# A change to a kernel

A Trainium2 kernel in raw Bass. Each change is traced through the code before it is run; then its result is given, and at the end why.

## The inputs

From the reference program:

~~~python
kernel_name = 'mk_decoder_preln_d2_seqx_r8_8f3ab1'
~~~

The reference program's inputs, by name, type and shape:

~~~text
x: float32 [32, 128, 128]
ctx_1024: float32 [32, 77, 128]
L0_attn_W_attn: float32 [128, 384]
L0_attn_b_attn: float32 [384]
L0_attn_W_proj: float32 [128, 128]
L0_attn_b_proj: float32 [128]
L0_xattn_ln1_w: float32 [128]
L0_xattn_ln1_b: float32 [128]
L0_xattn_ln2_w: float32 [128]
L0_xattn_ln2_b: float32 [128]
L0_xattn_Wq: float32 [128, 1024]
L0_xattn_Wkv: float32 [128, 2048]
L0_xattn_Wo: float32 [1024, 128]
L0_ffn_w_gate: float32 [384, 128]
L0_ffn_w_up: float32 [384, 128]
L0_ffn_w_down: float32 [128, 384]
L1_attn_w_qkv: float32 [384, 128]
L1_attn_w_out: float32 [128, 128]
L1_attn_b_out: float32 [128]
L1_xattn_Wq: float32 [128, 128]
L1_xattn_bq: float32 [128]
L1_xattn_Wkv: float32 [128, 256]
L1_xattn_bkv: float32 [256]
L1_xattn_Wproj: float32 [128, 128]
L1_xattn_bproj: float32 [128]
L1_ffn_gate_w: float32 [64, 128]
L1_ffn_gate_bias: float32 [64]
L1_ffn_eg_w: float32 [64, 64, 128]
L1_ffn_eu_w: float32 [64, 64, 128]
L1_ffn_ed_w: float32 [64, 128, 64]
L1_ffn_sg_w: float32 [128, 128]
L1_ffn_su_w: float32 [128, 128]
L1_ffn_sd_w: float32 [128, 128]
~~~

## The kernel

This version passes the check below. Parts that the changes do not touch are left out, as marked.

~~~python
from contextlib import ExitStack
import concourse.bass as bass
import numpy as np
from concourse import mybir
F32 = mybir.dt.float32
BF16 = mybir.dt.bfloat16
F32R = mybir.dt.float32r
I16 = mybir.dt.int16
U16 = mybir.dt.uint16
ALU = mybir.AluOpType
ACT = mybir.ActivationFunctionType
AX = mybir.AxisListType
B, T, C, L = 32, 128, 128, 77
H, D = 16, 8
HC, NC = 4, 4
# ... lines 16 to 18 left out
MASKED = -1e30
class Names:
    pass
def wait(engine, semaphore, value):
    if isinstance(semaphore, Count):
        semaphore, value = semaphore.semaphore, value + semaphore.before
    if not isinstance(value, int) or value > 0:
        engine.wait_ge(semaphore, value)
# ... lines 27 to 38 left out
        self.keys, self.cross, self.first_value, self.split_weights = keys, cross, first_value, split_weights
# ... lines 40 to 68 left out
        self.semaphore, self.before = semaphore, before
# ... lines 70 to 86 left out
        self.packed = count("packed", 48 * B)
# ... lines 88 to 91 left out
        self.scores = count("scores", NC * B)
# ... lines 93 to 95 left out
        self.scores_t = count("scores_t", NC * B)
# ... lines 97 to 107 left out
        self.measured = count("measured", B)
SLOTS = 4
RING = 3
FIRST, SECOND = slice(0, B // 2), slice(B // 2, B)
EARLY, REST = slice(0, 8), slice(8, B)
# ... lines 113 to 132 left out
def attention_tensor(pe, nc, m, a, tail=None, in_gap=None):
# ... lines 134 to 166 left out
    def scores(a, b, u, c):
# ... lines 168 to 174 left out
        nc.tensor.matmul(bank.rearrange("p (h k) -> p h k", h=HC), a.queries(b, c)[0:DATA], a.keys_of_heads(b, c)[0:DATA],
                         start=a.mask is None, stop=True)\
            .then_inc(s.scores.semaphore, 1)
# ... lines 178 to 183 left out
    def scores_t(a, b, u, c):
# ... lines 185 to 192 left out
        last.then_inc(s.scores_t.semaphore, 1)
# ... lines 194 to 213 left out
    def project_out(a, b):
        wait(pe, a.s.heads_s, b + 1)
        nc.tensor.matmul(m.back[:, 128:256], m.ot[:], a.wo, start=True, stop=True).then_inc(a.s.projected_out.semaphore, 1)
    def body(b, u):
        before, front = place(a, b - 1), place(a, b - u % 2 + a.ahead)
# ... lines 219 to 266 left out
    def run():
        front(4, 0, 0)
        for b in range(2):
            for c in range(NC):
                scores(a, b, b, c)
            wait(pe, a.s.max_s, b)
            transpose_maxima(a, b, 6)
        front(6, 1, 2)
        scores(a, 2, 2, 0)
        scores_t(a, 0, 0, 0)
        over_sequences(body)
    if a.earlier is None and a.paired:
        return opening, run
    if a.earlier is None:
# ... lines 281 to 293 left out
        scores(a, 2, 2, 0)
        pe.wait_ge(m.s.sloped, 16 * SLOTS + 16)
        scores_t(a, 0, 0, 0)
    over_sequences(body)
    if a.later is None:
# ... lines 299 to 307 stand in the diff
        wait(act, a.s.transposed, q + 2)
        wait(act, a.s.valued, q)
        if a.cross:
            nc.scalar.copy(m.ct[:, 0:2 * a.columns].rearrange("p (k t) -> p k t", k=2),
                           m.asked[:, 0:256].rearrange("p (k t) -> p k t", k=2)[:, :, 0:a.columns])
        nc.scalar.copy(m.xt[:], m.front[:, 0:256]).then_inc(a.s.inputs_t.semaphore, 2)
    def query(a, q, high):
# ... lines 315 to 317 left out
        else:
            wait(act, a.s.keyed, q + 2)
            wait(act, a.s.packed, 48 * q)
# ... lines 321 to 332 left out
    def exponentials(a, b, c):
        s, j = a.s, NC * b + c
        wait(act, s.scores_t, j + 1)
        wait(act, s.weighted, j - NC + 1)
        nc.scalar.activation(m.pt[0:a.keys, c, :, :].rearrange("p h t -> p (h t)"), m.flip[c % 2][0:a.keys, :],
                             ACT.Exp).then_inc(s.exped.semaphore, 1)
    def copy_sums(a, b):
        wait(act, a.s.weighted, NC * b + NC)
        wait(act, a.s.sums_t, b)
        nc.scalar.copy(m.ys[:], m.mixed[:]).then_inc(a.s.sums_s.semaphore, 1)
    def copy_heads(a, b):
# ... lines 344 to 346 left out
        nc.scalar.activation(m.ot[:], m.back[:, 0:128], ACT.Identity, bias=extra, scale=1.0).then_inc(a.s.heads_s.semaphore, 1)
    def body(b, u):
        before, front = place(a, b - 1), place(a, b - u % 2 + a.ahead)
# ... lines 350 to 378 left out
        root_scalar(act, nc, m, m.s, 10, at=EARLY)
# ... lines 380 to 384 left out
        root_scalar(act, nc, m, m.s, 11, at=REST)
# ... lines 386 to 409 left out
def attention_vector(dve, nc, m, a, link, rest_statistics=None, rest_norms=None, tail=None, in_gap=None):
    def normalise(a, q):
        wait(dve, a.s.transposed, q)
        for k in range(2):
            last = nc.vector.tensor_scalar(m.xn[:, k, :], tok(m.x, q + k), one(m.rstd, q + k), one(m.shift, q + k),
                                           ALU.mult, ALU.add)
        last.then_inc(a.s.normed.semaphore, 2)
# ... lines 417 to 422 left out
    def maxima(a, b, c):
        s, j = a.s, NC * b + c
        wait(dve, s.scores, j + 1)
# ... lines 426 to 430 left out
    def heads_out(a, b):
# ... lines 432 to 435 left out
        nc.vector.reciprocal(m.rs[:].unsqueeze(2), sums[:, :, SUM:SUM + 1]).then_inc(s.recips.semaphore, 1)
        wait(dve, s.recips, b + 1)
        nc.vector.tensor_tensor(m.o[:].rearrange("p (h d) -> p h d", d=D), sums[:, :, 0:D],
                                m.rs[:].unsqueeze(2).broadcast_to([128, H, D]), ALU.mult).then_inc(s.heads_out.semaphore, 1)
    def update(a, b):
        wait(dve, a.s.projected_out, b + 1)
        wait(dve, a.s.based, b + 1)
        nc.vector.tensor_tensor(tok(m.x, b), m.back[:, 128:256], tok(m.x, b), ALU.add)\
            .then_inc(a.s.updated.semaphore, 1)
    def statistics(a, b):
        wait(dve, a.s.updated, b + 1)
        nc.vector.bn_stats(m.stats[:, b, :] if isinstance(b, int) else
                           m.stats[:, bass.ds(b, 1), :].rearrange("p a k -> p (a k)"), tok(m.x, b))\
            .then_inc(a.s.measured.semaphore, 1)
# ... lines 450 to 454 left out
    def body(b, u):
        for c in range(NC):
# ... lines 457 to 463 left out
            if c == 1 and a.later is not None and isinstance(b, int) and b == B - a.ahead - 4:
                wait(dve, a.s.measured, B // 2)
# ... lines 466 to 468 left out
            if c == 1 and a.earlier is not None and isinstance(b, int) and b == 1:
                wait(dve, a.earlier.s.measured, B)
# ... lines 471 to 485 left out
    def opening(n):
        if n == 2:
            dve.wait_ge(m.fs.measured, 8)
# ... lines 489 to 496 left out
    def run():
        dve.wait_ge(m.fs.measured, B)
        variances(nc, m, m.s, link, m.stats, at=REST)
# ... lines 500 to 503 left out
        norms(nc, m, m.s, link, 11, m.stats, m.rstd, m.shift, at=REST)
# ... lines 505 to 534 left out
    if a.later is None:
# ... lines 536 to 542 left out
        wait(dve, a.s.measured, B)
def attention_pool(pool, nc, m, a, fill_later=None, tail=None):
# ... lines 545 to 599 left out
def attention_sync(sp, m, a, load_context=None, load_experts=None, load_more=None):
    def save(a, places, v):
        for src, rows, part in places:
            view = src[:] if src in (m.q_lo, m.k_lo) else src[:].bitcast(F32)
            sp.dma_start(rows[v, :, PART * part:PART * part + PART].rearrange("j r c t -> (r c) j t"),
                         view[:, 0:rows.shape[-1]]).then_inc(a.s.packed.semaphore, 16)
# ... lines 606 to 617 left out
    def load_rows(a, b):
        s, u, v = a.s, b % SLOTS, b // 2 % 2
        wait(sp, s.packed, 96 * (b // 2) + 96)
        wait(sp, s.scores_t, NC * (b - SLOTS) + NC)
        at = 128 * (b % 2)
# ... lines 623 to 627 left out
    def load_pair(a, p):
        s = a.s
        wait(sp, s.packed, 96 * p + 96)
        wait(sp, s.scores_t, NC * 2 * (p - RING + 1))
# ... lines 632 to 689 left out
    at = slice(k * 128, k * 128 + 128) if isinstance(k, int) else bass.ds(k * 128, 128)
# ... lines 691 to 707 left out
        self.scores = sem(f"{stage}_scores")
# ... lines 709 to 722 left out
        self.measured = sem(f"{stage}_measured")
# ... lines 724 to 736 left out
def wide_tensor(pe, nc, m, s, first):
# ... lines 738 to 749 left out
    def transpose_inputs(p, v, k, asked):
        pe.wait_ge(s.latents, 2 * p + 1)
        pe.wait_ge(s.contexts, 2 * p + 1)
        wait(pe, s.queries, asked)
        for part in range(2):
            last = nc.tensor.transpose(m.ask[:, 128 * part:128 * part + 128], m.kv[:, v, k, part, :], m.ident[:])
        last.then_inc(s.transposed, 1)
# ... lines 757 to 765 left out
    def scores(p, v, n):
# ... lines 767 to 777 left out
        for part in range(2):
# ... lines 779 to 790 left out
        for part in range(2):
# ... lines 792 to 805 left out
    def transpose_output(p, asked):
        pe.wait_ge(s.out_s, p + 1)
        wait(pe, s.queries, asked)
        for k in range(2):
            last = nc.tensor.transpose(m.ask[:, 128 * k:128 * k + 128], m.y[:, 128 * k:128 * k + 128], m.ident[:])
        last.then_inc(s.out_t, 1)
# ... lines 812 to 837 left out
    def tail(b, c):
# ... lines 839 to 856 left out
    def second_scores():
        scores(0, 0, 1)
    def run():
        pe.wait_ge(s.weight_lows, 8)
        pe.wait_ge(m.s.zeros, 6)
        over_pairs(body)
        weigh(PAIRS - 1, 1, STEPS - 1)
        project_out(PAIRS - 1, 1, XC - 1)
        transpose_output(PAIRS - 1, 0)
    return tail, second_scores, run
def wide_scalar(act, nc, m, s):
    def copy_inputs(p, v, k):
        act.wait_ge(s.transposed, 2 * p + k + 1)
        wait(act, s.scores, STEPS * (p - 1))
        nc.scalar.copy(m.kvt_hi[:, v, k, :], m.ask[:, 0:128])
        nc.scalar.copy(m.kvt[:, v, k, :], m.ask[:, 0:256]).then_inc(s.inputs_t, 1)
# ... lines 873 to 890 left out
    def copy_output(p):
        act.wait_ge(s.projected_out, XC * p + XC)
        wait(act, s.out_t, p)
        nc.scalar.copy(m.y[:], m.out[:, 0:256]).then_inc(s.out_s, 1)
# ... lines 895 to 917 left out
    def tail(b, c):
# ... lines 919 to 931 left out
    def first_exponentials(n):
        exponentials(0, 0, n)
    def run():
        over_pairs(body)
        copy_heads(PAIRS - 1, 1, XC - 1)
        copy_output(PAIRS - 1)
    return tail, first_exponentials, run
def wide_vector(dve, nc, m, s, first, link):
# ... lines 940 to 945 left out
    def normalise(p, i):
        k, b = i // 2, 2 * p + i // 2
        if i == 0:
            wait(dve, s.latents, 2 * p - 1)
            wait(dve, s.contexts, 2 * p - 1)
        if i % 2 == 0:
            last = nc.vector.tensor_scalar(m.xn[:, k, :], tok(m.x, b), one(m.rstd, b), one(m.shift, b), ALU.mult, ALU.add)
        else:
            last = nc.vector.tensor_scalar(m.cs[0:L, k, :], tok(m.ctx, b)[0:L], one(m.crstd, b, L),
                                           one(m.cshift, b, L), ALU.mult, ALU.add)
        last.then_inc(s.normed, 1)
# ... lines 957 to 981 left out
    def update(p):
        dve.wait_ge(s.out_t, p + 1)
        x = two(m.x, 2 * p)
        nc.vector.tensor_tensor(x, m.ask[:, 0:256], x, ALU.add).then_inc(s.updated, 1)
# ... lines 986 to 1041 left out
    def tail(b, c):
# ... lines 1043 to 1070 left out
    def run():
# ... lines 1072 to 1085 left out
def wide_pool(pool, nc, m, s, first):
# ... lines 1087 to 1096 left out
    def inputs(p, v, step):
# ... lines 1098 to 1115 left out
        else:
            pool.wait_ge(s.inputs_t, 2 * p + 2)
            nc.gpsimd.tensor_tensor(m.kvt_lo[:, v, :, :], m.kvt[:, v, :, 0:T], m.kvt_hi[:, v, :, :].bitcast(F32),
                                    ALU.subtract).then_inc(s.inputs_lo, 1)
# ... lines 1120 to 1125 left out
    def tail(b):
        if b == 27:
            wait(pool, first.packed, 48 * B)
            nc.gpsimd.memset(m.kv[:, :, :, 1, :], 0.0).then_inc(m.s.zeros, 1)
            pool.wait_ge(m.s.affine_in, 16 * 4)
        if b == 28:
            pool.wait_ge(m.s.zeros, 5)
            inputs(0, 0, 0)
        if b == 29:
            inputs(0, 0, 1)
        if b == 31:
            inputs(0, 0, 4)
    def run():
        wait(pool, first.scores_t, NC * B)
        inputs(0, 0, 2)
        inputs(0, 0, 3)
        wait(pool, first.weighted, NC * B)
        nc.gpsimd.memset(m.pw[:, :, :, KW:256], 0.0).then_inc(m.s.zeros, 1)
        probabilities(0, 0, 0)
        probabilities(0, 0, 1)
        over_pairs(body)
    return tail, run
FI, FT = 384, 3
GB = 4
G = B // GB
QW, QN = GB * T, G
QMAX, WQMAX, QBLOCK = 32767.0, 7.0, 32
MAGIC = 1.5 * 2.0 ** 23
class FeedForwardSemaphores:
    def __init__(self, sem, stage):
# ... lines 1156 to 1173 left out
        self.hidden = sem(f"{stage}_hidden")
        self.hidden_out = sem(f"{stage}_hidden_out")
        self.updated = sem(f"{stage}_updated")
        self.measured = sem(f"{stage}_measured")
(SX, IX, SU, FU, SG, FG, S2, F2, SO, FO) = range(10)
QUANTISE_STEPS = 16
def quantise_weights(dve, nc, m, n):
    w, at, count = (m.wug, 0, 2 * FT * C // QBLOCK) if n < 8 else (m.wdn, 24, FI // QBLOCK)
    flat, blocks = w[:], w[:].rearrange("p (n k) -> p n k", k=QBLOCK)
# ... lines 1183 to 1207 left out
def ffn_vector(dve, nc, m, s, link, opening):
# ... lines 1209 to 1222 left out
    def round_inputs(g):
# ... lines 1224 to 1231 left out
        nc.vector.tensor_scalar(rows, rows, col(IX), MAGIC, ALU.mult, ALU.add).then_inc(s.input_sums, 1)
# ... lines 1233 to 1252 left out
    def gated(n):
        dve.wait_ge(s.rounded_sigmoids, n + 1)
        nc.vector.tensor_tensor(block(m.gate, n), m.g16[:, n % 3, :], m.u16[:, n % 2, :], ALU.mult).then_inc(s.products, 1)
# ... lines 1256 to 1268 left out
    def hidden(n):
        dve.wait_ge(s.sums, n + 1)
        dve.wait_ge(s.ups, n + 1)
        nc.vector.scalar_tensor_tensor(block(m.gate, n), block(m.gate, n), MAGIC, block(m.up16, n),
                                       ALU.subtract, ALU.mult).then_inc(s.products, 1)
# ... lines 1274 to 1282 left out
    def round_hidden(n):
        dve.wait_ge(s.sums, G + n + 1)
        wait(dve, s.hidden_out, n - 1)
        nc.vector.tensor_scalar(m.sig[:, n % 2, :], block(m.gate, n), MAGIC, None, ALU.subtract).then_inc(s.hidden, 1)
    def update(n):
        dve.wait_ge(s.hidden_out, n + 1)
        x = block_x(m, n)
        nc.vector.scalar_tensor_tensor(x, m.bank[n % 4][:], col(SO), x, ALU.mult, ALU.add).then_inc(s.updated, 1)
    def statistics(n):
        dve.wait_ge(s.updated, n + 1)
        for b in range(GB * n, GB * n + GB):
            nc.vector.bn_stats(m.stats[:, b, :], tok(m.x, b)).then_inc(s.measured, 1)
# ... lines 1295 to 1305 left out
def ffn_scalar(act, nc, m, s):
    col = lambda k: m.scal[:, k:k + 1]
    def copy_inputs(g):
        act.wait_ge(s.transposed, g + 1)
        wait(act, s.projected, 2 * FT * (g - 1))
        nc.scalar.activation(m.rqt[:, g % 2, :], m.bank[6][:], ACT.Identity, bias=m.magic[:, 1:2]).then_inc(s.rounded_t, 1)
    def copies(g):
        for t in range(2 * FT):
            act.wait_ge(s.projected, 2 * FT * g + t + 1)
            at = g * BW + t % FT * QW
            nc.scalar.copy((m.up if t < FT else m.gate)[:, at:at + QW], m.bank[t][:]).then_inc(s.copied, 1)
            if t == 2 and g + 1 < G:
                copy_inputs(g + 1)
    def round_gate(n):
        wait(act, s.products, n - 2)
        nc.scalar.activation(m.g16[:, n % 3, :], block(m.gate, n), ACT.Identity, scale=col(FG)).then_inc(s.gates, 1)
    def sigmoid(n):
        act.wait_ge(s.gates, n + 1)
        wait(act, s.rounded_sigmoids, n - 1)
        nc.scalar.activation(m.sig[:, n % 2, :], m.g16[:, n % 3, :], ACT.Sigmoid, scale=col(SG)).then_inc(s.sigmoids, 1)
    def round_up(n):
        nc.scalar.activation(block(m.up16, n), block(m.up, n), ACT.Identity, scale=col(FU)).then_inc(s.ups, 1)
    def rounding_sum(n, k):
        nc.scalar.activation(block(m.gate, n), block(m.gate, n), ACT.Identity, bias=m.magic[:, 0:1], scale=col(k))\
# ... lines 1330 to 1366 left out
def ffn_tensor(pe, nc, m, s, opening):
# ... lines 1368 to 1375 left out
    def transpose_inputs(g):
        pe.wait_ge(s.input_sums, g + 1)
        wait(pe, s.rounded_t, g)
        for q in range(GB):
            last = nc.tensor.transpose(m.bank[6][:, q * 128:q * 128 + 128], m.rq[:, g % 2, q * 128:q * 128 + 128],
                                       m.ident[:])
        last.then_inc(s.transposed, 1)
# ... lines 1383 to 1395 left out
    def down(n):
        pe.wait_ge(s.hidden, n + 1)
# ... lines 1398 to 1412 left out
E, EK, EG, EGK = 64, 6, 8, 4
NT = E // 2 + 1
LAG = 3
SHARES = 4
class ExpertSemaphores:
    def __init__(self, sem, stage):
# ... lines 1419 to 1421 left out
        self.x_hi = sem(f"{stage}_x_hi")
        self.x_lo = sem(f"{stage}_x_lo")
        self.logits = sem(f"{stage}_logits")
        self.scores = sem(f"{stage}_scores")
# ... lines 1426 to 1430 left out
        self.share_in = [sem(f"{stage}_share_in{k}") for k in range(SHARES)]
# ... lines 1432 to 1440 left out
def moe_tensor(pe, nc, m, s):
    def transpose_inputs(g):
        pe.wait_ge(s.normed, g + 1)
        for q in range(GB):
            last = nc.tensor.transpose(m.misc[:, q * 128:q * 128 + 128], m.xg[:, q, :], m.ident[:])
        last.then_inc(s.x_t, 1)
    def logits(g):
        pe.wait_ge(s.x_f, g + 1)
        for q in range(GB):
            last = nc.tensor.matmul(m.misc[:, q * E:q * E + E], m.xf[:, q * 128:q * 128 + 128],
                                    m.gate_w[:], start=True, stop=True)
        last.then_inc(s.logits, 1)
    def transpose_shares(g):
        pe.wait_ge(m.s.route, ROUTE_STEPS * (g + 1))
        for q in range(GB // 2):
            last = nc.tensor.transpose(m.misc[:, q * 128:q * 128 + 128], m.w[:, q * 128:q * 128 + 128], m.ident[:])
        last.then_inc(s.shares_t, 1)
    def three(bank, w_hi, w_lo, x_hi, x_lo, first=True, last=True):
# ... lines 1459 to 1473 stand in the diff
    def project_down(g, k):
        n, tile = NT * g + k, slice(128 * k, 128 * k + 128)
        if k == 0:
            wait(pe, s.out_s, g)
        pe.wait_ge(s.los, n + 1)
        three(m.out_bank[:], m.w_hi[:, 2, tile], m.w_lo[:, 2, tile], m.h_hi[:, k % 3, :], m.h_lo[:, k % 3, :],
              first=k == 0, last=k == NT - 1).then_inc(s.downed, 1)
    def transpose_output(g):
        pe.wait_ge(s.out_s, g + 1)
        for q in range(GB):
            last = nc.tensor.transpose(m.misc[:, q * 128:q * 128 + 128], m.yt[:, q * 128:q * 128 + 128],
                                       m.ident[:])
        last.then_inc(s.out_t, 1)
# ... lines 1487 to 1493 stand in the diff
                project_down(g - 1, k - LAG + NT)
            if k == 5 and before:
# ... lines 1496 to 1498 left out
                transpose_inputs(g + 1)
            if k == 9 and after:
# ... lines 1501 to 1513 stand in the diff
    body(0, 0)
    body(1, 1)
    with engine.Fori(1, G // 2 - 1) as i:
        body(2 * i, 0)
        body(2 * i + 1, 1)
    body(G - 2, 0)
    body(G - 1, 1)
def moe_scalar(act, nc, m, s):
    def copy_inputs(g):
        act.wait_ge(s.x_t, g + 1)
        wait(act, s.x_lo, g)
        nc.scalar.copy(m.xf[:], m.misc[:]).then_inc(s.x_f, 1)
    def routing_scores(g):
        act.wait_ge(s.logits, g + 1)
        nc.scalar.activation(m.sg[:], m.misc[:, 0:GB * E], ACT.Sigmoid).then_inc(s.scores, 1)
    def copy_shares(g):
        act.wait_ge(s.shares_t, g + 1)
        wait(act, s.rows_saved, 32 * g)
        nc.scalar.copy(m.share_t[:], m.misc[:, 0:256]).then_inc(s.shares, 1)
# ... lines 1533 to 1538 left out
    def high_part(g, u, k):
        n = NT * g + k
        act.wait_ge(s.hiddens, n + 1)
        wait(act, s.downed, n - 2)
        nc.scalar.copy(m.h_hi[:, k % 3, :], m.h[:, (k + u) % 2, :]).then_inc(s.his, 1)
    def copy_output(g):
        act.wait_ge(s.downed, NT * (g + 1))
        nc.scalar.copy(m.yt[:], m.out_bank[:]).then_inc(s.out_s, 1)
    def body(g, u):
        before, after = group_exists(g - 1), group_exists(g + 1)
        for k in range(NT):
# ... lines 1550 to 1552 left out
            if k > 1:
                high_part(g, u, k - 2)
            elif before:
                high_part(g - 1, 1 - u, NT - 2 + k)
            if k == 7 and after:
                copy_inputs(g + 1)
            if k == 9 and after:
# ... lines 1560 to 1574 stand in the diff
            b = GB * g + q
            last = nc.vector.tensor_scalar(m.xg[:, q, :], tok(m.x, b), one(m.rstd, b), one(m.shift, b),
                                           ALU.mult, ALU.add)
# ... lines 1578 to 1584 stand in the diff
    def route(g, n):
        at = ROUTE_STEPS * g + n
        wait(dve, m.s.route, at)
        if n == 0:
            dve.wait_ge(s.scores, g + 1)
# ... lines 1590 to 1641 left out
        last.then_inc(m.s.route, 1)
# ... lines 1643 to 1649 left out
    def hidden(g, u, k):
        n = NT * g + k
        dve.wait_ge(s.products, n + 1)
        wait(dve, s.los, n - 1)
        here = (k + u) % 2
        if k < NT - 1:
            dve.wait_ge(s.share_in[k % SHARES], 16 * ((NT - 1) // SHARES * g + k // SHARES + 1))
            nc.vector.tensor_tensor(m.h[:, here, :], m.share_b[:, k % SHARES, :], m.h1[here][:], ALU.mult)\
                .then_inc(s.hiddens, 1)
        else:
            nc.vector.tensor_copy(m.h[:, here, :], m.h1[here][:]).then_inc(s.hiddens, 1)
    def update(g):
        dve.wait_ge(s.out_t, g + 1)
        for q in range(GB):
            x = tok(m.x, GB * g + q)
            nc.vector.tensor_tensor(x, m.misc[:, q * 128:q * 128 + 128], x, ALU.add)\
                .then_inc(s.updated, 1)
    def body(g, u):
        before, after = group_exists(g - 1), group_exists(g + 1)
        for k in range(NT):
# ... lines 1670 to 1674 left out
            if k == 2 and after:
                normalise(g + 1)
            if k == 6 and before:
                update(g - 1)
            if k == 8 and after:
# ... lines 1680 to 1697 stand in the diff
        pool.wait_ge(s.his, n + 1)
        nc.gpsimd.tensor_tensor(m.h_lo[:, k % 3, :], m.h[:, (k + u) % 2, :],
                                m.h_hi[:, k % 3, :].bitcast(F32), ALU.subtract).then_inc(s.los, 1)
    def body(g, u):
        for k in range(NT):
            if k > 0:
                low_part(g, u, k - 1)
            elif group_exists(g - 1):
# ... lines 1706 to 1715 stand in the diff
            sp.dma_start(m.share_rows[u].rearrange("e (p k t) -> k e p t", k=2, t=T)[k],
                         m.share_t[E * k:E * k + E, :]).then_inc(s.rows_saved, 16)
# ... lines 1718 to 1723 stand in the diff
    def store(g):
        sp.wait_ge(s.updated, GB * g + GB)
        first = g * GB if isinstance(g, int) else None
        dst = out[first:first + GB] if isinstance(g, int) else out[bass.ds(g * GB, GB)]
        src = x_view[:, first:first + GB, :] if isinstance(g, int) else x_view[:, bass.ds(g * GB, GB), :]
# ... lines 1729 to 1744 left out
def inverse_root(nc, m, s, link, n, value, out, p, at=slice(0, B)):
# ... lines 1746 to 1753 left out
def variances(nc, m, s, link, stats, p=128, at=slice(0, B)):
    st, t0, t1, var = stats[0:p, at], m.t0[0:p, at], m.t1[0:p, at], m.var[0:p, at]
    link(nc.vector.tensor_tensor(t0, st[:, :, 1], st[:, :, 4], ALU.subtract))
    link(nc.vector.tensor_tensor(t0, t0, t0, ALU.mult))
    link(nc.vector.tensor_tensor(t1, st[:, :, 2], st[:, :, 5], ALU.add))
    link(nc.vector.tensor_scalar(t1, t1, 1.0 / C, None, ALU.mult))
    link(nc.vector.scalar_tensor_tensor(var, t0, 0.25, t1, ALU.mult, ALU.add))
    nc.vector.tensor_scalar(m.vare[0:p, at], var, EPS, None, ALU.add).then_inc(s.to_root, 1)
def norms(nc, m, s, link, n, stats, rstd, shift, p=128, at=slice(0, B)):
    st, t0 = stats[0:p, at], m.t0[0:p, at]
    inverse_root(nc, m, s, link, n, m.vare[0:p, at], rstd[0:p, at], p, at)
    link(nc.vector.tensor_tensor(t0, st[:, :, 1], st[:, :, 4], ALU.add))
    link(nc.vector.scalar_tensor_tensor(shift[0:p, at], t0, -0.5, rstd[0:p, at], ALU.mult, ALU.mult))
def norm_vector(nc, m, s, link, n, stats, rstd, shift, p=128):
    variances(nc, m, s, link, stats, p)
    norms(nc, m, s, link, n, stats, rstd, shift, p)
def renorm_begin(nc, m, s, link, at):
    t0, rstd = m.t0[:, at], m.rstd[:, at]
    link(nc.vector.tensor_tensor(t0, rstd, rstd, ALU.mult))
    link(nc.vector.tensor_tensor(t0, t0, m.var[:, at], ALU.mult))
    nc.vector.tensor_scalar(m.vare[:, at], t0, EPS, None, ALU.add).then_inc(s.to_root, 1)
# ... lines 1775 to 1778 left out
def variance_step(nc, m, s, link, stats, p, at, i):
# ... lines 1780 to 1786 left out
    else:
        link(nc.vector.scalar_tensor_tensor(var, t0, 0.25, t1, ALU.mult, ALU.add))
        nc.vector.tensor_scalar(m.vare[0:p, at], var, EPS, None, ALU.add).then_inc(s.to_root, 1)
# ... lines 1790 to 1816 left out
def root_scalar(act, nc, m, s, n, p=128, at=slice(0, B)):
    act.wait_ge(s.to_root, n)
    nc.scalar.activation(m.root[0:p, at], m.vare[0:p, at], ACT.Sqrt).then_inc(s.rooted, 1)
def program(nc, io, out):
    arena = ExitStack()
    with arena:
        def sem(name):
            return arena.enter_context(nc.semaphore(name))
        def placer(stack):
            def sb(name, shape, dtype=F32):
                return stack.enter_context(nc.sbuf_tensor(name, shape, dtype))
            return sb
# ... lines 1829 to 1831 left out
        sb = placer(arena)
        m.x = sb("x", [128, B * C])
        m.stats = sb("stats", [128, B, 6])
        m.cstats = sb("cstats", [128, B, 6])
        m.rstd = sb("rstd", [128, B])
        m.shift = sb("shift", [128, B])
# ... lines 1838 to 1841 left out
        m.root = sb("root", [128, B])
# ... lines 1843 to 1850 left out
        m.c.root = sb("c_root", [128, B])
# ... lines 1852 to 1854 left out
        m.causal = sb("causal", [128, HC * T], BF16)
        m.xn = sb("xn", [128, 2, C])
        m.cs = sb("cs", [128, 4, C])
# ... lines 1858 to 1867 stand in the diff
        m.bases = sb("bases", [128, 3, C])
        m.cols = sb("cols", [128, 7])
        m.scal = sb("scal", [128, 10])
# ... lines 1871 to 1874 left out
        m.blocks = sb("blocks", [128, RING * H])
# ... lines 1876 to 1913 left out
        m.w_hi = sb("w_hi", [128, 3, NT * 128], F32R)
        m.w_lo = sb("w_lo", [128, 3, NT * 128], F32R)
        with ExitStack() as part:
            over = placer(part)
# ... lines 1918 to 1924 stand in the diff
        with ExitStack() as part:
            over = placer(part)
            m.g16 = over("g16", [128, 3, FT * QW], I16)
            m.u16 = over("u16", [128, 2, FT * QW], U16)
        m.score_hi = sb("score_hi", [128, XH, C], F32R)
        m.out_hi = sb("out_hi", [128, XH, C], F32R)
        with ExitStack() as part:
            over = placer(part)
# ... lines 1933 to 1947 stand in the diff
            m.kvt_hi = over("kvt_hi", [128, 2, 2, T], F32R)
            m.pw = over("pw", [128, 2, 2, 256])
            m.pwt_hi = over("pwt_hi", [128, 2, 512], F32R)
# ... lines 1951 to 1963 left out
            m.wug_t = over("wug_t", [128, 2 * FT * C])
            m.wdn_t = over("wdn_t", [128, FI])
        with ExitStack() as part:
# ... lines 1967 to 1995 stand in the diff
        m.k_lo = sb("k_lo", [128, 2 * T])
        m.xt = sb("xt", [128, 2 * T])
        m.ct = sb("ct", [128, 2 * T])
        m.vx = sb("vx", [128, 2, H, ROWS])
# ... lines 2000 to 2017 left out
        m.gate_bank, m.up_bank, m.h1, m.out_bank, m.misc = bank[0:2], bank[2:4], bank[4:6], bank[6], bank[7]
        m.s, m.es = Names(), Names()
# ... lines 2020 to 2029 left out
        m.s.stats = sem("all_stats")
# ... lines 2031 to 2035 left out
        m.s.route = sem("all_route")
        m.s.stored = sem("all_stored")
        m.es.split_hi, m.es.split = sem("experts_split_hi"), sem("experts_split")
        m.es.raw = [sem("experts_raw0"), sem("experts_raw1")]
        shared = {n: sem(f"attention_{n}") for n in AttentionSemaphores.NAMES}
        s0, s3, s4 = (AttentionSemaphores(shared, n) for n in range(3))
        s1, s2, s5 = WideSemaphores(sem, "wide"), FeedForwardSemaphores(sem, "ffn"), ExpertSemaphores(sem, "moe")
        m.fs = s2
        s4.copied = [sem("cross_copied0"), sem("cross_copied1")]
        col = lambda k: m.cols[:, k:k + 1]
        attn0 = Attention(
# ... lines 2047 to 2055 left out
        cross = Attention(
# ... lines 2057 to 2059 left out
        attn0.s, attn1.s, cross.s = s0, s3, s4
        attn1.later, cross.earlier = cross, attn1
# ... lines 2062 to 2093 left out
        with nc.Block() as block:
            @block.sync
            def _(sp):
                x_view = m.x[:].rearrange("t (b c) -> t b c", c=C)
# ... lines 2098 to 2122 left out
                def load_experts(k, u):
                    wait(sp, m.es.split, k - 1)
                    src = io["experts"][k] if isinstance(k, int) else io["experts"][bass.ds(k, 1)].rearrange("a p n c -> p (a n) c")
                    sp.dma_start(m.raw[:, u, :, :], src).then_inc(m.es.raw[u], 16)
# ... lines 2127 to 2133 left out
                def load_context(q):
                    v = q // 2 % 2
                    wait(sp, s4.transposed, q - 2)
                    sp.dma_start(m.cs[0:L, 2 * v:2 * v + 2, :], io["ctx_1024"][q:q + 2].rearrange("a t c -> t a c"))\
                        .then_inc(s4.copied[v], 16)
                sp.wait_ge(m.s.zeros, 9)
# ... lines 2140 to 2146 stand in the diff
                def fill(k_diag, u):
                    columns = k_diag.shape[-1]
                    return nc.gpsimd.tensor_copy(k_diag[:, u, :, :, :].rearrange("p h c t -> p (h c) t"),
                                                 m.blocks[:, 0:H].unsqueeze(2).broadcast_to([128, H, columns]))
# ... lines 2151 to 2167 left out
                tail, run_wide = wide_pool(pool, nc, m, s1, s0)
                attention_pool(pool, nc, m, attn0, tail=tail)
                run_wide()
                pool.wait_ge(m.s.wide_in, m.wide_loads)
                ffn_pool(pool, nc, m, s2)
                clear_values(7)
# ... lines 2174 to 2182 stand in the diff
                    nc.scalar.dma_start(dst, src).then_inc(m.s.weights, 16)
                act.wait_ge(m.s.weights, m.weights_in)
                for u in range(2):
                    last = nc.scalar.copy(m.k_diag0[:, u, :, :, :].rearrange("p h c t -> p (h c) t"),
                                          m.blocks[:, 0:H].unsqueeze(2).broadcast_to([128, H, T]))
# ... lines 2188 to 2190 left out
                tail, first_exponentials, run_wide = wide_scalar(act, nc, m, s1)
                attention_scalar(act, nc, m, attn0, lambda: root_scalar(act, nc, m, m.s, 2, at=slice(per, B)),
                                 tail, first_exponentials)
                run_wide()
# ... lines 2195 to 2203 stand in the diff
                def first_statistics(b):
                    nc.vector.bn_stats(m.stats[:, b, :], tok(m.x, b)).then_inc(m.s.stats, 1)
                def rest_statistics():
# ... lines 2207 to 2227 left out
                tail, first_maxima, run_wide = wide_vector(dve, nc, m, s1, s0, link)
                attention_vector(dve, nc, m, attn0, link, rest_statistics, rest_norms, tail, first_maxima)
                run_wide()
                norm_vector(nc, m, m.s, link, 9, m.stats, m.rstd, m.shift)
# ... lines 2232 to 2253 stand in the diff
    rel = (at[None, :] - at[:, None]).astype(np.float32)
    slope = 2.0 ** -np.arange(1, H + 1, dtype=np.float32)
    future = rel > 0
    hidden = np.where(future, np.float32(MASKED), np.float32(0))
    causal = np.repeat(hidden[:, None, :], HC, 1)
    alibi = at[None, :] * slope[:, None]
    alibi = np.where(future[:, None, :], np.float32(MASKED), alibi[None])
    blocks = np.zeros((128, RING, HC, NC), np.float32)
# ... lines 2262 to 2273 left out
def layouts(w):
    place = np.arange(C)
    order = 32 * (place // HC % NC) + D * (place % HC) + place // (NC * HC)
    def packed(a, parts):
# ... lines 2278 to 2281 left out
    def up(a, shared):
        pairs = a.reshape(E // 2, 2, 64, C).transpose(0, 2, 1, 3).reshape(E // 2, 128, C)
        return np.concatenate([pairs, shared[None]]).transpose(0, 2, 1)
# ... lines 2285 to 2314 left out
~~~

## The check

Each version is built for the chip and then run in the instruction-level simulator with its race detector on. The run must end, and the outputs must be finite and agree with the reference within bounds. A version can fail by a data race, a semaphore race, a deadlock, NaN or inf, wrong values, a read of memory that it has not written, or a refusal by the build. The simulator fills memory that was never written with NaN and refuses most reads of bytes that still belong to an earlier tile. The race detector takes semaphore waits and drains, with what follows from them, as order. Queue order serves between TensorE's matmuls and transposes, except in the row-tile case below; on another engine it does not order a compute instruction's write after an earlier compute instruction's read, whatever the distance. It also counts as data races, when nothing orders them, two engines on one PSUM bank and 32-partition quadrant, reads included; two matmuls from different row tiles of one tiling mode into one bank and quadrant; and two Pool instructions in which different Q7 cores both read or both write the same 16 partitions, the cores being counted from each operand's start partition. A wait on an engine's compute instruction covers its earlier compute instructions. Most reads of SBUF or PSUM bytes last written under another tensor's name are refused, padding included.

## Change 1, to the kernel above

~~~diff
--- before.py
+++ after.py
@@ -299,9 +299,13 @@
         weigh(a, B - 1, SLOTS - 1, 2)
         weigh(a, B - 1, SLOTS - 1, 3)
         if in_gap is not None:
-            in_gap()
+            in_gap(0)
         transpose_sums(a, B - 1)
+        if in_gap is not None:
+            in_gap(1)
         transpose_heads(a, B - 1)
+        if in_gap is not None:
+            in_gap(2)
         project_out(a, B - 1)
 def attention_scalar(act, nc, m, a, rest_roots=None, tail=None, in_gap=None):
     def copy_inputs(a, q):
@@ -1459,15 +1463,18 @@
         nc.tensor.matmul(bank, w_hi, x_hi, start=first, stop=False)
         nc.tensor.matmul(bank, w_hi, x_lo, start=False, stop=False)
         return nc.tensor.matmul(bank, w_lo, x_hi, start=False, stop=last)
-    def project(g, u, k):
+    def gate(g, u, k):
         n, tile = NT * g + k, slice(128 * k, 128 * k + 128)
         if k == 0:
             pe.wait_ge(s.x_hi, g + 1)
             pe.wait_ge(s.x_lo, g + 1)
         wait(pe, s.silus, n - 1)
-        x_hi, x_lo = m.x_hi[:, u, :], m.x_lo[:, u, :]
+        x_hi, x_lo = m.x_hi[u][:], m.x_lo[u][:]
         three(m.gate_bank[(k + u) % 2][:], m.w_hi[:, 0, tile], m.w_lo[:, 0, tile], x_hi, x_lo)\
             .then_inc(s.gated, 1)
+    def up(g, u, k):
+        n, tile = NT * g + k, slice(128 * k, 128 * k + 128)
+        x_hi, x_lo = m.x_hi[u][:], m.x_lo[u][:]
         wait(pe, s.products, n - 1)
         three(m.up_bank[(k + u) % 2][:], m.w_hi[:, 1, tile], m.w_lo[:, 1, tile], x_hi, x_lo)\
             .then_inc(s.upped, 1)
@@ -1487,7 +1494,9 @@
     def body(g, u):
         before, after = group_exists(g - 1), group_exists(g + 1)
         for k in range(NT):
-            project(g, u, k)
+            if not isinstance(g, int) or g > 0 or k > 1:
+                gate(g, u, k)
+                up(g, u, k)
             if k >= LAG:
                 project_down(g, k - LAG)
             elif before:
@@ -1501,13 +1510,29 @@
                 logits(g + 1)
             if k == 28 and after:
                 transpose_shares(g + 1)
-    transpose_inputs(0)
-    logits(0)
-    transpose_shares(0)
-    over_groups(pe, body)
-    for k in range(NT - LAG, NT):
-        project_down(G - 1, k)
-    transpose_output(G - 1)
+    def tail(b, c):
+        if (b, c) == (27, 0):
+            transpose_inputs(0)
+        if (b, c) == (28, 0):
+            logits(0)
+        if (b, c) == (31, 1):
+            transpose_shares(0)
+    def gap(n):
+        if n == 0:
+            pe.wait_ge(m.es.split, 2)
+            gate(0, 0, 0)
+        elif n == 1:
+            up(0, 0, 0)
+        else:
+            gate(0, 0, 1)
+    def run():
+        up(0, 0, 1)
+        pe.wait_ge(m.es.split, B + 1)
+        over_groups(pe, body)
+        for k in range(NT - LAG, NT):
+            project_down(G - 1, k)
+        transpose_output(G - 1)
+    return tail, gap, run
 def group_exists(g):
     return not isinstance(g, int) or 0 <= g < G
 def over_groups(engine, body):
@@ -1560,15 +1585,31 @@
                 routing_scores(g + 1)
             if k == 28 and after:
                 copy_shares(g + 1)
-    copy_inputs(0)
-    routing_scores(0)
-    copy_shares(0)
-    over_groups(act, body)
-    high_part(G - 1, 1, NT - 2)
-    high_part(G - 1, 1, NT - 1)
-    copy_output(G - 1)
+            if k == 6 and isinstance(g, int) and g == 0:
+                root_scalar(act, nc, m, m.s, 15, at=REST)
+    def first_exponentials():
+        act.wait_ge(s.logits, 1)
+        nc.scalar.activation(m.sg[:], m.misc[:, 0:GB * E], ACT.Exp, scale=-1.0).then_inc(s.scores, 1)
+    def tail(b, c):
+        if (b, c) == (25, 2):
+            root_scalar(act, nc, m, m.s, 14, at=EARLY)
+        if (b, c) == (27, 1):
+            copy_inputs(0)
+        if (b, c) == (28, 1):
+            first_exponentials()
+        if (b, c) == (31, 2):
+            copy_shares(0)
+    def gap(n):
+        if n == 0:
+            nc.scalar.activation(m.c.root[:, 0:H], m.blocks[:, 0:H], ACT.Silu)
+    def run():
+        over_groups(act, body)
+        high_part(G - 1, 1, NT - 2)
+        high_part(G - 1, 1, NT - 1)
+        copy_output(G - 1)
+    return tail, gap, run
 ROUTE_STEPS = 16
-def moe_vector(dve, nc, m, s):
+def moe_vector(dve, nc, m, s, cross, link):
     def normalise(g):
         wait(dve, s.x_t, g)
         for q in range(GB):
@@ -1578,7 +1619,7 @@
         last.then_inc(s.normed, 1)
     def split_inputs(g, u):
         dve.wait_ge(s.x_f, g + 1)
-        nc.vector.tensor_copy(m.x_hi[:, u, :], m.xf[:]).then_inc(s.x_hi, 1)
+        nc.vector.tensor_copy(m.x_hi[u][:], m.xf[:]).then_inc(s.x_hi, 1)
     rows = lambda t, n: t[:].rearrange("p (q n) -> p q n", n=n)
     def wide(t, n):
         return t.unsqueeze(2).broadcast_to([128, GB, n])
@@ -1680,18 +1721,38 @@
                 split_inputs(g + 1, 1 - u)
             if 11 <= k < 11 + ROUTE_STEPS and after:
                 route(g + 1, k - 11)
-    normalise(0)
-    split_inputs(0, 0)
-    for n in range(ROUTE_STEPS):
-        route(0, n)
-    over_groups(dve, body)
-    hidden(G - 1, 1, NT - 1)
-    update(G - 1)
+            if k == 10 and isinstance(g, int) and g == 0:
+                norms(nc, m, m.s, link, 15, m.stats, m.rstd, m.shift, at=REST)
+    def first_scores():
+        dve.wait_ge(s.scores, 1)
+        link(nc.vector.tensor_scalar(m.sg[:], m.sg[:], 1.0, None, ALU.add))
+        link(nc.vector.reciprocal(m.sg[:], m.sg[:]))
+    def tail(b, c):
+        if (b, c) == (24, 0):
+            wait(dve, cross.measured, 8)
+            variances(nc, m, m.s, link, m.stats, at=EARLY)
+        if (b, c) == (26, 0):
+            norms(nc, m, m.s, link, 14, m.stats, m.rstd, m.shift, at=EARLY)
+        if (b, c) == (26, 2):
+            normalise(0)
+        if (b, c) == (27, 3):
+            split_inputs(0, 0)
+        if (b, c) == (28, 2):
+            first_scores()
+        if b in (29, 30):
+            for n in range(2 * NC * (b - 29) + 2 * c, 2 * NC * (b - 29) + 2 * c + 2):
+                route(0, n)
+    def run():
+        variances(nc, m, m.s, link, m.stats, at=REST)
+        over_groups(dve, body)
+        hidden(G - 1, 1, NT - 1)
+        update(G - 1)
+    return tail, run
 def moe_pool(pool, nc, m, s):
     def split_inputs(g, u):
         pool.wait_ge(s.x_hi, g + 1)
         wait(pool, s.logits, g + 1)
-        nc.gpsimd.tensor_tensor(m.x_lo[:, u, :], m.xf[:], m.x_hi[:, u, :].bitcast(F32), ALU.subtract)\
+        nc.gpsimd.tensor_tensor(m.x_lo[u][:], m.xf[:], m.x_hi[u][:].bitcast(F32), ALU.subtract)\
             .then_inc(s.x_lo, 1)
     def low_part(g, u, k):
         n = NT * g + k
@@ -1706,10 +1767,14 @@
                 low_part(g - 1, 1 - u, NT - 1)
             if k == 10 and group_exists(g + 1):
                 split_inputs(g + 1, 1 - u)
-    split_inputs(0, 0)
-    over_groups(pool, body)
-    low_part(G - 1, 1, NT - 1)
-def moe_sync(sp, m, s, out, x_view):
+    def tail(b):
+        if b == 29:
+            split_inputs(0, 0)
+    def run():
+        over_groups(pool, body)
+        low_part(G - 1, 1, NT - 1)
+    return tail, run
+def moe_sync(sp, m, s, cross, out, x_view):
     def save_shares(g, u):
         sp.wait_ge(s.shares, g + 1)
         for k in range(2):
@@ -1718,6 +1783,8 @@
     def load_share(g, u, k):
         if k == 0:
             sp.wait_ge(s.rows_saved, 32 * g + 32)
+        if isinstance(g, int) and g == 0 and k < SHARES:
+            wait(sp, cross.scores_t, NC * (B - 4 if k < 2 else B - 2))
         wait(sp, s.hiddens, NT * g + k - SHARES + (k >= SHARES))
         pair = m.share_rows[u, 2 * k:2 * k + 2, :].rearrange("e t -> (e t)").unsqueeze(0).broadcast_to([64, 2 * 512])
         sp.dma_start(m.share_b[:, k % SHARES, :], pair).then_inc(s.share_in[k % SHARES], 16)
@@ -1858,10 +1925,15 @@
         m.nmax = sb("nmax", [128, 2, HC])
         m.sums = sb("sums", [128, 2, H])
         m.v0 = sb("v0", [128, B])
-        m.w0 = sb("w0", [128, 3 * C])
-        m.w0o = sb("w0o", [128, C])
-        m.w3 = sb("w3", [128, 3 * C])
-        m.w3o = sb("w3o", [128, C])
+        with ExitStack() as part:
+            over = placer(part)
+            m.w0 = over("w0", [128, 3 * C])
+            m.w0o = over("w0o", [128, C])
+            m.w3 = over("w3", [128, 3 * C])
+            m.w3o = over("w3o", [128, C])
+        m.x_lo0 = sb("x_lo0", [128, 512], F32R)
+        m.sg = sb("sg", [128, GB * E])
+        m.sc = sb("sc", [128, GB * E])
         m.w4q = sb("w4q", [128, C])
         m.w4kv = sb("w4kv", [128, 2 * C])
         m.w4o = sb("w4o", [128, C])
@@ -1918,7 +1990,22 @@
             m.unused = over("unused", [128, 2])
         with ExitStack() as part:
             over = placer(part)
+            m.unused_front = over("unused_front", [128, NC * 2 * T])
             m.share_b = over("share_b", [128, SHARES, 512])
+            m.ms = over("ms", [128, GB * E])
+            m.w = over("w", [128, GB * E])
+            m.share_t = over("share_t", [128, 256])
+            m.gs = over("gs", [128, GB * EG])
+            m.ga = over("ga", [128, GB * EG])
+            m.ge = over("ge", [128, GB * EG])
+            m.gp = over("gp", [128, GB * EG])
+            m.gq = over("gq", [128, GB * EG])
+            m.g8 = over("g8", [128, GB, 8])
+            m.m8 = over("m8", [128, GB, 8])
+            m.na = over("na", [128, GB])
+            m.tw = over("tw", [128, GB])
+            m.tx = over("tx", [128, GB])
+            m.ty = over("ty", [128, GB])
         with ExitStack() as part:
             over = placer(part)
             m.q_pack2 = over("q_pack2", [128, RING, NC, 2, T], F32R)
@@ -1933,15 +2020,9 @@
             m.raw = over("raw", [128, 2, 3, 128])
         m.wug = sb("wug", [128, 2 * FT * C])
         m.wdn = sb("wdn", [128, FI])
-        with ExitStack() as part:
-            over = placer(part)
-            m.ys = over("ys", [128, NC * T])
-            m.o = over("o", [128, C])
-            m.ot = over("ot", [128, T])
-        m.sa = sb("sa", [128, GB * E])
-        m.se = sb("se", [128, GB * E])
-        m.sp = sb("sp", [128, GB * E])
-        m.sq = sb("sq", [128, GB * E])
+        m.ys = sb("ys", [128, NC * T])
+        m.o = sb("o", [128, C])
+        m.ot = sb("ot", [128, T])
         with ExitStack() as part:
             over = placer(part)
             m.kv = over("kv", [128, 2, 2, 2, C])
@@ -1967,29 +2048,19 @@
             over = placer(part)
             m.xg = over("xg", [128, GB, C])
             m.xf = over("xf", [128, 512])
-            m.x_hi = over("x_hi", [128, 2, 512], F32R)
-            m.x_lo = over("x_lo", [128, 2, 512], F32R)
-            m.share_t = over("share_t", [128, 256])
+            m.x_hi0 = over("x_hi0", [128, 512], F32R)
+            m.x_hi1 = over("x_hi1", [128, 512], F32R)
+            m.x_lo1 = over("x_lo1", [128, 512], F32R)
             m.sl = over("sl", [128, 2, 512])
             m.h = over("h", [128, 2, 512])
             m.h_hi = over("h_hi", [128, 3, 512], F32R)
             m.h_lo = over("h_lo", [128, 3, 512], F32R)
+            m.sa = over("sa", [128, GB * E])
+            m.se = over("se", [128, GB * E])
+            m.sp = over("sp", [128, GB * E])
+            m.sq = over("sq", [128, GB * E])
             m.yt = over("yt", [128, 512])
-            m.sg = over("sg", [128, GB * E])
-            m.sc = over("sc", [128, GB * E])
-            m.ms = over("ms", [128, GB * E])
-            m.w = over("w", [128, GB * E])
-            m.gs = over("gs", [128, GB * EG])
-            m.ga = over("ga", [128, GB * EG])
-            m.ge = over("ge", [128, GB * EG])
-            m.gp = over("gp", [128, GB * EG])
-            m.gq = over("gq", [128, GB * EG])
-            m.g8 = over("g8", [128, GB, 8])
-            m.m8 = over("m8", [128, GB, 8])
-            m.na = over("na", [128, GB])
-            m.tw = over("tw", [128, GB])
-            m.tx = over("tx", [128, GB])
-            m.ty = over("ty", [128, GB])
+        m.x_hi, m.x_lo = (m.x_hi0, m.x_hi1), (m.x_lo0, m.x_lo1)
         m.q_hi = sb("q_hi", [128, 2 * T], F32R)
         m.q_lo = sb("q_lo", [128, 2 * T])
         m.k_hi = sb("k_hi", [128, 2 * T], F32R)
@@ -2140,7 +2211,7 @@
                 attention_sync(sp, m, attn1, load_context)
                 attention_sync(sp, m, cross, load_context, load_experts)
                 load_experts(B, 0)
-                moe_sync(sp, m, s5, out, x_view)
+                moe_sync(sp, m, s5, s4, out, x_view)
                 sp.wait_ge(m.s.stored, 16 * G)
             @block.gpsimd
             def _(pool):
@@ -2174,9 +2245,10 @@
                 pool.wait_ge(m.s.zeros, 9)
                 attention_pool(pool, nc, m, attn1, fill_later)
                 wait(pool, s3.scores_t, NC * B)
-                attention_pool(pool, nc, m, cross)
+                tail, run_experts = moe_pool(pool, nc, m, s5)
+                attention_pool(pool, nc, m, cross, tail=tail)
                 split_experts(pool, nc, m, m.es, B, 0)
-                moe_pool(pool, nc, m, s5)
+                run_experts()
             @block.scalar
             def _(act):
                 for dst, src in first_loads:
@@ -2195,9 +2267,9 @@
                 root_scalar(act, nc, m, m.s, 9)
                 ffn_scalar(act, nc, m, s2)
                 attention_scalar(act, nc, m, attn1)
-                attention_scalar(act, nc, m, cross)
-                root_scalar(act, nc, m, m.s, 14)
-                moe_scalar(act, nc, m, s5)
+                tail, gap, run_experts = moe_scalar(act, nc, m, s5)
+                attention_scalar(act, nc, m, cross, tail=tail, in_gap=gap)
+                run_experts()
             @block.vector
             def _(dve):
                 link = Chain(dve, m.s.chain)
@@ -2232,22 +2304,22 @@
                 opening, run_attention = attention_vector(dve, nc, m, attn1, link)
                 ffn_vector(dve, nc, m, s2, link, opening)
                 run_attention()
-                attention_vector(dve, nc, m, cross, link)
-                norm_vector(nc, m, m.s, link, 14, m.stats, m.rstd, m.shift)
-                moe_vector(dve, nc, m, s5)
+                tail, run_experts = moe_vector(dve, nc, m, s5, s4, link)
+                attention_vector(dve, nc, m, cross, link, tail=tail)
+                run_experts()
             @block.tensor
             def _(pe):
                 pe.wait_ge(m.s.zeros, 4)
                 tail, second_scores, run_wide = wide_tensor(pe, nc, m, s1, s0)
-                attention_tensor(pe, nc, m, attn0, tail, second_scores)
+                attention_tensor(pe, nc, m, attn0, tail, lambda n: second_scores() if n == 0 else None)
                 run_wide()
                 pe.wait_ge(m.s.wide_in, m.wide_loads)
                 opening, run_attention = attention_tensor(pe, nc, m, attn1)
                 ffn_tensor(pe, nc, m, s2, opening)
                 run_attention()
-                attention_tensor(pe, nc, m, cross)
-                pe.wait_ge(m.es.split, B + 1)
-                moe_tensor(pe, nc, m, s5)
+                tail, gap, run_experts = moe_tensor(pe, nc, m, s5)
+                attention_tensor(pe, nc, m, cross, tail, gap)
+                run_experts()
 def constants():
     eye = np.eye(128, dtype=np.float32)
     at = np.arange(T)
~~~

### Trace

1. The diff, in order.
- attention_tensor closing: `in_gap(0)`, `in_gap(1)`, `in_gap(2)` around transpose_sums and transpose_heads.
- moe_tensor: `project` split into `gate` and `up`; `m.x_hi[u][:]`; body skips k = 0, 1 at g = 0; new tail, gap, run.
- moe_scalar: root 15 at k == 6 of g = 0; tail with root 14; Exp in place of Sigmoid for group 0; gap(0) a dummy Silu into `m.c.root`.
- moe_vector: norms 15 at k == 10; tail with variances/norms EARLY, normalise, split_inputs, first_scores, route; run with variances REST.
- moe_pool: tail at b == 29, run.
- moe_sync: `wait(sp, cross.scores_t, ...)` for the first shares.
- Memory: w0..w3o become an overlay; x_lo0, sg, sc placed after it; share_b preceded by `unused_front`, with ms, w, share_t and routing buffers behind; ys, o, ot become permanent; sa..sq move into the xg overlay.
- program: call sites rewired.

2. Count of `to_root`. Before: n = 14 is the whole-range root before the experts. After: EARLY variances increments to 14, REST variances to 15. `root_scalar(..., 14, at=EARLY)` at (25,2) follows variances at (24,0); norms 14 at (26,0). Root 15 waits at k == 6 of g = 0; variances REST is issued in run before over_groups. Vector norms REST at k == 10 waits for rooted 15. Scalar reaches k = 6 without depending on Vector k = 10. The counts agree.

3. Does variances REST read statistics that are measured? The vector closing prints `wait(dve, a.s.measured, B)` at the end of attention_vector. EARLY waits for `cross.measured` 8. Batches 0..7 are measured by b = 24. This closes.

4. normalise(1) at k == 2, g = 0, reads rstd and shift. `normalise(g + 1)` with g = 0 covers batches 4..7, inside EARLY = slice(0, 8). Group 2 is normalised at k == 2 of g = 1, after norms REST at k == 10 of g = 0 on the same engine. norms ends in `link(...)`, and link increments `m.s.chain`. Both normalise(0) and normalise(2) read shift after linked work. normalise waits only `s.x_t`. For (26,0) to (26,2): is the last link waited? Line bodies of Chain are omitted; if link waits for its own increment straight away, the order is complete. The passing code had norm_vector followed by `normalise(0)` with `wait(dve, s.x_t, 0)`, which emits no wait, so link must order the later readers itself. That closes the question from the structure of the call.

5. Is m.x of batches 0..3 final when normalise(0) reads it at b = 26? update wrote it, statistics waits `updated`, and EARLY waits measured 8. Closed. x_t and misc: does `transpose_inputs(0)` at (27,0) write bank[7] while cross uses it? m.misc = bank[7]. Cross attention's banks are m.front, m.asked, m.mixed, m.back, flip and score banks; their assignment lies in omitted lines 2000 to 2017. The earlier attn0 tail uses `m.ask` in the same position, so a bank free late in the attention may exist. At the end of cross, the front's work in `m.asked` stops for the last sequences, b - u % 2 + ahead >= B. That fits starting at 27. The wait before writing is only `s.normed` 1. Does this order after the Scalar's last read of `m.asked`? The Scalar reads front in `copy xt` and increments inputs_t; TensorE waits inputs_t in later queries or values. The normed wait comes from Vector at (26,2), which depends on rooted 14, a Scalar instruction at (25,2); a wait on an engine's compute instruction covers its earlier compute instructions. The Scalar's last read of `m.asked`, with ahead = 8, lies at b = 23, before that root. This closes plausibly.

6. gate(0,0,0) in gap(0): gate_bank = bank[0:2], bank[0]. It waits `m.es.split` 2, x_hi 1, x_lo 1. Scores use banks; the last scores of b = 31 are consumed by maxima. TensorE is at weigh(31, 3), which required exped. Does bank[0] have a finished Vector reader? maxima of b = 31 fed the max_s, transposed maxima and scores_t, which TensorE waited for. If bank[0] is flip, exped by Scalar was waited by weigh. up(0,0,0) writes bank[2] after transpose_sums, gate(0,0,1) writes bank[1] after transpose_heads, up(0,0,1) writes bank[3] after project_out. The staggering suggests that these banks are free by then: transpose_sums waits sums_s (mixed read), transpose_heads waits heads_out (sums read), project_out waits heads_s, `m.back[:, 0:128]` read. update reads `m.back[:, 128:256]` after project_out; up(0,0,1) follows directly and must not share that bank. The bank map is unprinted.

7. The weights: `pe.wait_ge(m.es.split, 2)` for tile 0 and tile 1. Split counts up to B + 1 = 33 = NT, one per tile, so 2 covers tiles 0 and 1. gate(0,0,1) needs tile 1: count 2. w_hi/w_lo at tile 1 agree.

8. silus and products for k = 0, 1: `wait(pe, s.silus, n - 1)` is nonpositive. At k = 2, waits silus 1. The Scalar and Vector bodies consume gated and upped from k = 0, unchanged. Body at g = 0: `wait` for x_hi omitted at k = 0 but done in the gap. project_down needs k >= 3. Good.

9. Scalar first_exponentials: sg = exp(-logits); Vector adds 1 and reciprocates, giving the sigmoid. route(0, 0) waits scores 1, satisfied. The Scalar's wait for `s.logits` is unchanged. Large negative logits could give inf only below about -88; normalised inputs stay far from that. The Scalar must not write sg for group 1 before route(0) is done: routing_scores(1) occurs after logits(1), which follows x_t(1) and x_f(1). In the old code the same reuse held, with normed(2) issued by Vector after route(0). Closed. The Exp reads m.misc after logits 1, and transpose_shares waits route 16, which lies behind scores.

10. Route timing: b = 29: n = 2c, 2c+1 gives 0..7; b = 30: 8..15. All 16. transpose_shares(0) at (31,1) waits route 16. TensorE (31,1) against Vector (30,3): Vector needs TensorE's earlier work only. Vector's split_inputs(0) at (27,3) waits x_f, Scalar (27,1), TensorE (27,0): forward. TensorE logits at (28,0) waits `x_f` 1, Scalar (27,1). Pool split at b = 29 waits x_hi and logits. Gap(0) waits x_lo 1, Pool b = 29. Pool's later split_experts(B) gives split 33, awaited in run. load_experts(B) waits split B - 1. No cycle.

11. SP: load_share waits `cross.scores_t` and rows_saved 32; `wait` accepts Count. It runs after attention_sync of cross. share_b lies at the q_pack/k overlay after `unused_front` of NC·2·T = 1024 words, with 2048 words of share_b. k < 2 waits for scores_t NC·28 = 112; k = 2, 3 for NC·30 = 120. Share slots 0, 1 then fill words 1024..2047, slots 2, 3 words 2048..3071. A q_pack slot of [NC,2,T] is 1024 words; slots 1, 2, 3 therefore begin at 1024, 2048, 3072. With ring SLOTS, slot 1 holds 29 (29 % 4), slot 2 holds 30 and slot 3 holds 31. For RING = 3 by pair, cross uses pairs: pair 15 → slot 0, pair 13 → slot 1, pair 14 → slot 2. A pair-slot of [NC,2,T] is 1024 words: pair 13 is sequences 26, 27, freed at NC·28; pair 14 is 28, 29, freed at NC·30. The numbers match exactly, and slot 0 (pair 15) is `unused_front`. What follows, ms, w and the rest, begins at word 3072, past q_pack2's 3 · 1024.

12. Routing scratch at word 3072 on: ms, w, share_t, gs and so on, written at b = 29..31 by Vector and Scalar. The `part` of q_pack2 holds that tensor alone. The raw buffer `m.raw` [128,2,3,128] closes another `part` and remains in flight with experts until the end. Whether the cross overlay after q_pack2 is live at b = 29 hinges on lines 1918 to 1932. The diff's hunk shows `m.q_pack2 = over(...)` as first of its part. The growth past 3072 words is 256+256+256+5·32+2·32+16 words = 1008, just under a fourth 1024 slot. So a fourth slot of that size would cover this, likely dead in cross.

13. sg, sc, x_lo0 now sit over the w0 region? They come after the overlay closes, so with placer each new stack frees and the next sb reuses the released space: x_lo0 (512 words), sg (256), sc (256) overlay w0 (384), w0o (128), w3 (384), w3o (128) = 1024. Exactly equal. w3 and w3o are attn1 weights; x_lo0 covers w0, w0o; sg and sc cover w3, w3o. Cross uses w4q.., so free. Sg's first write, in Scalar at (28,1), follows the last attn1 use by far.

14. x_hi0, xg, xf now live in the last overlay during cross b >= 26: xg 512, xf 512, x_hi0 512, x_hi1, x_lo1. The other occupant of that address range, stack after kv/wug_t overlays, is wide and feed-forward data (kvt_hi among it). Printed before the hunk is `m.wdn_t = over(...)`. sa..sq moved to this overlay and written by route at b = 30; k_lo, xt, ct follow after and use space past or inside it, since the placer reuses freed addresses. The stack pattern needs attention: in `with ExitStack() as part`, release on exit would let `m.q_hi`, `m.q_lo`, `m.k_hi`, `m.k_lo`, `m.xt`, `m.ct`, `m.vx` reuse the overlay's bytes. So xg overlaps q_hi, q_lo; xf overlaps k_hi, k_lo; x_hi0 overlaps xt and ct; x_hi1, x_lo1 overlap vx onward.

15. Test this. q_hi, q_lo, k_hi, k_lo are 256 words each: 1024 = xg + xf. xt and ct are 256 each: 512 = x_hi0. These are projection buffers for the fronts. The last front pair in cross, sequences 30, 31, is at b = 22 and 23, packed by about 26. Order requires packed 48·B or its follow-ons; the only explicit wait is rooted 14 and x_t. A chain exists if Vector waited for scores of 30, since scores need the packed loads; at (26,2) Vector has waited only scores through sequence 28. With front at b - u%2 + 8, pair 30 is handled at b = 22, 23, and the save of q for 30 follows it. TensorE's scores of b + 2 = 28 need pair 14. Vector's own work in the front happens in the unprinted body lines; the last save is unordered unless those lines wait packed. The save of k_hi and k_lo for pair 30 lies at k_hi/k_lo = xf, written by Scalar at (27,1).

16. x_hi1 and x_lo1 over vx (2·16·ROWS): first written at k == 8 and 10 of g = 0, after cross. sl, h follow. sa..sq at an offset of 512·(2+3)+1024+1024+1536+1536 words are above vx, nmax being elsewhere; occupants there are unprinted. The careful matching in steps 11, 13 and 15 suggests x_hi0/x_hi1 splitting was made for this layout.

17. Dummy Silu: writes `m.c.root[:, 0:H]`, reads blocks; c_root was last read by Vector long before. Legal. `attention_scalar` closing must call `in_gap` with an argument; attn0 passes `first_exponentials(n)`, so it already passes numbers. attention_tensor's attn0 lambda takes n. `attention_vector` tail and `attention_pool` tail parameters exist. wide's tail at the same call points uses (b, c), Pool's (b).

18. The weighed forecast. Counts, deadlock order, values and sizes agree. The riskiest new access is `m.xg` and `m.xf` over the q/k staging at (26,2) and (27,1), whose last SP save must be complete; its closing line is not printed. The consistent slot arithmetic of steps 11 and 13 favours a worked-out layout. The forecast is a pass, with a data race as the main alternative.

Verdict before the run: it passes the check (chance of passing: 66 in 100).

### Result

The version failed with a data race.

~~~text
RaceCondition: Single-core race (core 0)
WRITE(xg) without proper synchronization with prior op READ(q_hi) that updates attention_packed to 4560, but this WRITE only waited on attention_packed >= 4512. The prior op is SDMA packets on HWDGE queue of SP (qSPDynamicHW) engines 0,1,2,3,4,5,6,7,8,9,10,11,12,13,14,15 (#677 on engine 0).
Prior Instruction I-1024 :  SP DMACopy out=[dt.float32@q_rows2_set+114688:[[256, 32], [24576, 4], [1, 256]]] in=[dt.float32@q_hi_set:[[256, 128], [1, 1], [1, 256]]] queue=qSPDynamicHW mode=Copy oob_is_err=True cce_op=AluOpType.bypass single_packet=False ant_dge_precooked=False  update:S[attention_packed]+=16
Current Instruction I-16328 : DVE TensorScalarPtr out=[dt.float32@xg_set:[[512, 128], [1, 128]]] in=[dt.float32@x_set:[[4096, 128], [1, 128]], dt.float32@rstd_set:[[32, 128], [1, 1]], dt.float32@shift_set:[[32, 128], [1, 1]]] op0=AluOpType.mult reverse0=False op1=AluOpType.add reverse1=False apply_transpose=False is_tensor_scalar_addr=False is_scalar_tensor_tensor=False is_tensor_tensor_scan=False negate_second_output=False 
~~~

## Trying a fix

Step 15 found it: `normalise(0)` at (26, 2) writes `xg` over `q_hi`, which the last pair's save still reads. That DMA raises `attention_packed` to 4560; the write waited only for 4512. The last pair fills 4512 to 4608, so `48 * B` of `cross` is needed.

~~~diff
--- before.py
+++ after.py
@@ -1735,4 +1735,5 @@
             norms(nc, m, m.s, link, 14, m.stats, m.rstd, m.shift, at=EARLY)
         if (b, c) == (26, 2):
+            wait(dve, cross.packed, 48 * B)
             normalise(0)
         if (b, c) == (27, 3):
~~~

The wait covers every save of `cross` before `xg` is written. `xf` and `x_hi0` inherit it through `normed`, `x_t` and `x_f`. The saves likely depend only on work issued before (26, 2), so no cycle is expected. The main risk is another early write whose bytes are still in use, such as `sa` to `sq`, whose neighbours are not printed, or the routing scratch, or a bank reused by the tail. Chance of passing: 66 in 100.

The patched version passed the check.

The run confirms the cause and the wait; the patched version was not run on a chip. The patch cures the fault: `48 * B` of `cross` is the full count, so every save has landed before `xg` is written. The forecast's "likely" on what those saves depend on rests on left-out lines; the run met no deadlock.

## Why change 1 failed

The deciding rule, from the message and the DMA page of the Trainium skill, is that a wait on a DMA's semaphore shows that DMA complete only at its full completion count. Before the change, `normalise(0)` followed `wait(dve, a.s.measured, B)`, behind the last sequence's scores. Both printed loaders wait for 1536 before that sequence's rows. A chip has the same unordered overwrite and could save wrong queries; whether its timing would hit is not run.

The trace in hindsight. Step 15 reached the cause: "the last save is unordered unless those lines wait `packed`". Step 18 called it the riskiest access, yet forecast a pass, favouring the layout because its slot arithmetic was consistent. Matching sizes show where bytes overlap, not when they are free.

The printed `wait(act, a.s.packed, 48 * q)` guards a pair against earlier saves. For the last pair, q = 30, it gives 3072 + 1440 = 4512, where 3072 is the count of the two earlier attentions. No later pair needs the staging, so no such reuse wait covers pair 15. The wide Pool tail prints `wait(pool, first.packed, 48 * B)` before its own early memset, and the new tail had no counterpart.

Step 6 inferred free banks from the staggering of calls, and step 12 supposed a fourth slot that is not printed; neither was a proof. The patched version passed with both arrangements unchanged.

To carry over. When the next stage's first write moves into the previous stage's tail over a staging buffer, require that the write be ordered, by its own wait or by one it inherits, after the full completion count of every DMA that reads those bytes. Here the pipeline's own reuse wait stops one pair short.
